# A change to a kernel

A Trainium2 kernel in raw Bass. Each change is traced through the code before it is run; then its result is given, and at the end why.

## The inputs

From the reference program:

~~~python
kernel_name = 'mk_macaron_d2_jaxref_r8_3e36d1'
~~~

The reference program's inputs, by name, type and shape:

~~~text
L0_attn_x: float32 [8, 256, 128]
L0_attn_Wqkv: float32 [384, 128]
L0_attn_Wout: float32 [128, 128]
L0_attn_bout: float32 [128]
L0_ffn_gate_w: float32 [128, 8]
L0_ffn_w1: float32 [8, 128, 512]
L0_ffn_w2: float32 [8, 512, 128]
L1_attn_W_q: float32 [128, 128]
L1_attn_b_q: float32 [128]
L1_attn_W_k: float32 [128, 128]
L1_attn_b_k: float32 [128]
L1_attn_W_v: float32 [128, 128]
L1_attn_b_v: float32 [128]
L1_attn_W_o: float32 [128, 128]
L1_attn_b_o: float32 [128]
L1_attn_rel_k_table: float32 [5, 8]
L1_attn_rel_v_table: float32 [5, 8]
L1_ffn_gate_W: float32 [8, 128]
L1_ffn_w1_e: float32 [8, 128, 512]
L1_ffn_w3_e: float32 [8, 128, 512]
L1_ffn_w2_e: float32 [8, 512, 128]
L1_ffn_w1_s: float32 [8, 128, 64]
L1_ffn_w3_s: float32 [8, 128, 64]
L1_ffn_w2_s: float32 [8, 64, 128]
~~~

## The kernel

This version passes the check below. Parts that the changes do not touch are left out, as marked.

~~~python
from contextlib import ExitStack
import numpy as np
import concourse.bass as bass
from concourse import mybir
FP32 = mybir.dt.float32
BF16 = mybir.dt.bfloat16
FP32R = mybir.dt.float32r
I32 = mybir.dt.int32
U32 = mybir.dt.uint32
ALU = mybir.AluOpType
ACT = mybir.ActivationFunctionType
AX = mybir.AxisListType
P = 128
B, S, D = 8, 256, 128
TPB = S // P
T = B * TPB
E = 8
F = 512
FT = F // P
NE = E + 1
SHARED = 0.5 * 0.5 / 8
GROUP = 4
TOP = 2
RING = 8
BLOCKS = (T * P * TOP + E * (P - 1)) // P
# ... lines 26 to 43 left out
class Net:
# ... lines 45 to 56 left out
        self.scores = ctx.enter_context(nc.psum_tensor("banks0to3", [P, 2, 2, 512], FP32))
        later = [ctx.enter_context(nc.psum_tensor(f"bank{n}", [P, 512], FP32)) for n in range(4, 8)]
        self.bank = [self.scores[:, n // 2, n % 2, :] for n in range(4)] + [b[:, :] for b in later]
# ... lines 60 to 77 left out
        views, at = {}, 0
# ... lines 79 to 84 left out
    def shared(self, name):
# ... lines 86 to 96 left out
    def fill(self, bank, many, columns=slice(0, 4 * P)):
        out = bank[:, columns]
        right = self.identb[:, :].unsqueeze(1).to_broadcast([P, out.shape[1] // P, P])
        for _ in range(many):
            self.nc.tensor.matmul(out, self.identb[:, :], right, start=True, stop=True, skip_group_check=True)
class Landed:
    def __init__(self, net, name, many):
        self.sem, self.base = net.shared(name)
        net.counts[name] = self.base + 16 * many
    def at(self, n):
        return self.base + 16 * n
class Chain:
    def __init__(self, eng, sem, base=0):
        self.eng, self.sem, self.base, self.n = eng, sem, base, 0
# ... lines 111 to 116 left out
class Tally:
    def __init__(self, net, name, per, turns=B):
        self.sem, self.base = net.shared(name)
        self.new = self.base == 0
        self.per = per
        net.counts[name] = self.base + turns * per
    def prime(self, eng):
        if self.new:
            eng.sem_inc(self.sem, 1)
    def at(self, n, k):
        return n * self.per + (self.base + k + 1)
class Spread:
    def __init__(self, net, name):
        self.net = net
# ... lines 131 to 137 left out
        net, v = self.net, self.net.nc.vector
# ... lines 139 to 149 left out
        at = slice(g * GROUP, (g + 1) * GROUP)
        v.tensor_scalar_add(net.vareps[:, at], net.mv[:, at, 1], EPS).then_inc(self.var_ready, 1)
    def gpsimd(self, pool, groups=range(T // GROUP)):
        net = self.net
# ... lines 154 to 160 left out
class Front:
    def __init__(self, net, name, gate_w, normed, early):
        self.net, self.gate_w, self.normed, self.early = net, gate_w, normed, early
# ... lines 164 to 171 left out
        self.lower = Tally(net, "front_lower", groups, 1)
# ... lines 173 to 181 left out
    def xn_ready(self, g):
        return (self.early_xn, g + 1) if g < self.early else (self.xn.sem, self.xn.at(0, g - self.early + 1))
    def lower_ready(self, g):
        return (self.early_lower, g + 1) if g < self.early else (self.lower.sem, self.lower.at(0, g - self.early + 1))
# ... lines 186 to 196 left out
        net = self.net
# ... lines 198 to 203 left out
    def early_copy(self, act, g):
        net, nc = self.net, self.net.nc
        act.wait_ge(self.early_xnT_psum, g + 1)
        nc.scalar.copy(net.xnT[:, self.columns(g)], net.bank[7])
        nc.scalar.copy(net.xnT_upper[:, self.columns(g)], net.bank[7]).then_inc(self.early_xnT, 1)
    def early_lower_part(self, pool, g):
        net, at = self.net, self.columns(g)
# ... lines 211 to 213 left out
    def early_logits(self, pe):
        pe.wait_ge(*self.net.gates_loaded)
        pe.wait_ge(self.early_xnT, self.early)
# ... lines 217 to 221 left out
        net = self.net
        return net.nc.tensor.matmul(net.bank[7][:, t * E:(t + 1) * E], net.xnT[:, t * P:(t + 1) * P], self.gate_w,
                                    start=True, stop=True)
    def vector(self, dve, chain, unit):
        net, v = self.net, self.net.nc.vector
        first, groups = self.early, T // GROUP
        def lower(g):
            at = self.columns(g)
            dve.wait_ge(self.xnT.sem, self.xnT.at(0, g - first + 1))
            v.tensor_tensor(net.xnT_lower[:, at], net.xnT[:, at], net.xnT_upper[:, at],
                            ALU.subtract).then_inc(self.lower.sem, 1)
# ... lines 233 to 257 left out
    def copies(self, act):
        net, nc = self.net, self.net.nc
        for g in range(self.early, T // GROUP):
            act.wait_ge(self.xnT_psum.sem, self.xnT_psum.at(0, g - self.early + 1))
            at = self.columns(g)
            nc.scalar.copy(net.xnT[:, at], self.bank_of(g))
            nc.scalar.copy(net.xnT_upper[:, at], self.bank_of(g)).then_inc(self.xnT.sem, 1)
    def exponentials(self, act):
        net = self.net
# ... lines 267 to 269 left out
        net = self.net
# ... lines 271 to 275 left out
    def group_logits(self, pe, g):
        pe.wait_ge(*self.net.gates_loaded)
        pe.wait_ge(self.xnT.sem, self.xnT.at(0, g - self.early + 1))
# ... lines 279 to 293 left out
    at = slice(t, t + 1)
    return ops.tensor_scalar(dst, net.x[:, at, :].rearrange("p a d -> p (a d)"), net.mv[:, at, 0],
                                       net.rstd[:, at], ALU.subtract, ALU.mult)
class ExpertChoice:
    def __init__(self, net, name, gate_w, w1, w2, loaded, weights=None, attention=None):
        self.net, self.gate_w, self.w1, self.w2, self.weights = net, gate_w, w1, w2, weights
        self.before = net.ready
# ... lines 301 to 313 left out
        self.turned = Tally(net, "choice_turned", 1, HALVES)
        self.routed = Tally(net, "choice_routed", 1, HALVES)
# ... lines 316 to 325 left out
        self.up = Tally(net, "choice_up", E, pairs)
        self.hidden = Tally(net, "choice_hidden", E, pairs)
        self.down = Tally(net, "choice_down", E, pairs)
# ... lines 329 to 332 left out
        net.ready = (self.added.sem, self.added.at(pairs, 0))
# ... lines 334 to 350 left out
        net, v, at = self.net, self.net.nc.vector, self.tiles_of(h)
# ... lines 352 to 358 left out
        net, v, at, chain = self.net, self.net.nc.vector, self.tiles_of(h), self.chains[h]
# ... lines 360 to 367 left out
        net, v = self.net, self.net.nc.vector
# ... lines 369 to 371 left out
        net, v, chain = self.net, self.net.nc.vector, self.chains[h]
# ... lines 373 to 376 left out
    def positions(self, dve, h):
        net, v, chain = self.net, self.net.nc.vector, self.chains[h]
# ... lines 379 to 382 left out
        chain.then_wait(v.tensor_tensor(net.posT[:, :], net.probT[:, :], net.leftT[:, :], ALU.mult))
        v.tensor_copy(net.posTb[h], net.posT[:, :]).then_inc(self.picked.sem, 1)
        assert chain.n == self.router_steps.per, chain.n
    def gates_and_positions(self, dve, h):
        net, v, at = self.net, self.net.nc.vector, self.tiles_of(h)
        dve.wait_ge(self.turned.sem, self.turned.at(h, 1))
# ... lines 389 to 391 left out
        ins.then_inc(self.routed.sem, 1)
        dve.wait_ge(self.routed.sem, self.routed.at(h, 1))
    def prime_vector(self, dve):
        for t in (self.xn, self.logit, self.router_steps, self.picked, self.routed, self.prepared,
                  self.spread, self.summed, self.added):
            t.prime(dve)
    def vector(self, dve):
        net, v = self.net, self.net.nc.vector
# ... lines 400 to 426 left out
        def spread(i, e):
            dve.wait_ge(self.bcast.sem, self.bcast.at(i, e // 2 + 1))
            dve.wait_ge(self.combined.sem, self.combined.at(i, max(e - 2, 0)))
            both = slice(e % 4, e % 4 + 2)
            v.tensor_scalar(net.back[:, both, :], net.bank[6].rearrange("p (a k) -> p a k", a=2),
                            net.number_col[:, :], None, ALU.is_equal).then_inc(self.spread.sem, 1)
        def add(i, e):
# ... lines 434 to 436 left out
            for q in range(4):
                t = i * 4 + q
                at = slice(t, t + 1) if isinstance(t, int) else bass.ds(t, 1)
                z = net.bank[4 + q // 2][:, (q % 2) * D:(q % 2 + 1) * D]
                if e == 0:
                    ins = v.tensor_scalar(net.acc[:, q, :], z, net.gate[:, at, e], None, ALU.mult)
                else:
                    ins = v.scalar_tensor_tensor(net.acc[:, q, :], z, net.gate[:, at, e], net.acc[:, q, :],
                                                 ALU.mult, ALU.add)
# ... lines 446 to 466 left out
        def experts(i, more):
# ... lines 468 to 492 left out
            at = slice(i * 4, i * 4 + 4) if isinstance(i, int) else bass.ds(i * 4, 4)
            v.scalar_tensor_tensor(net.x[:, at, :], net.accb[:, :, :], 0.5, net.x[:, at, :], ALU.mult,
# ... lines 495 to 497 left out
        net, g = self.net, self.net.nc.gpsimd
# ... lines 499 to 515 left out
    def later_pairs(self, pool):
        self.split_rows(pool, 2)
        self.split_rows(pool, 3)
        if self.weights:
# ... lines 520 to 522 left out
            for group in range(EARLY):
                front.early_rows(pool, group)
# ... lines 525 to 528 left out
    def copy_group(self, act, h, k):
        width = GROUP * P
        act.wait_ge(self.xnT_psum.sem, self.xnT_psum.at(h, k + 1))
        self.net.nc.scalar.copy(self.net.half_xnT[h][:, k * width:(k + 1) * width], self.bank_of(h, k)
                                ).then_inc(self.xnT.sem, 1)
    def exponentials(self, act, h):
        at = self.tiles_of(h)
# ... lines 536 to 538 left out
    def prime_scalar(self, act):
        for t in (self.xnT, self.exps, self.xgT, self.hidden, self.ycopied):
            t.prime(act)
    def scalar(self, act):
        net, nc = self.net, self.net.nc
# ... lines 544 to 547 left out
        def gathered(i):
            for b in range(2):
                act.wait_ge(self.gathered.sem, self.gathered.at(i, b + 1))
                nc.scalar.copy(net.xgT[:, :, b, :], net.bank[6 + b].rearrange("p (e k) -> p e k", e=E)
                               ).then_inc(self.xgT.sem, 1)
        def gelu(i, e):
            act.wait_ge(self.up.sem, self.up.at(i, e + 1))
            act.wait_ge(self.down.sem, self.down.at(i, max(e - 1, 0)))
            nc.scalar.activation(net.hid[:, e % 2, 0:4, :].rearrange("p f k -> p (f k)"), net.bank[e % 2],
                                 ACT.Gelu_apprx_tanh).then_inc(self.hidden.sem, 1)
        def results(i, e):
            act.wait_ge(self.down.sem, self.down.at(i, e + 1))
            act.wait_ge(self.combined.sem, self.combined.at(i, max(e - 1, 0)))
            nc.scalar.copy(net.y[:, e % 2, :], net.bank[2 + e % 2][:, 0:D]).then_inc(self.ycopied.sem, 1)
# ... lines 562 to 585 left out
        net = self.net
# ... lines 587 to 593 left out
    def router_logits(self, pe, h):
        net = self.net
        pe.wait_ge(*net.gates_loaded)
        pe.wait_ge(self.xnT.sem, self.xnT.at(h, 2))
        for t in range(HALF):
            if h and t == HALF // 2:
                net.fill(self.bank_of(h), 8, slice(P, 2 * P))
# ... lines 601 to 604 left out
        net = self.net
# ... lines 606 to 611 left out
    def turn_choice(self, pe, h):
        net = self.net
        pe.wait_ge(self.picked.sem, self.picked.at(h, 1))
        for k, src in enumerate((net.gateT, net.posT)):
# ... lines 616 to 618 left out
        ins.then_inc(self.turned.sem, 1)
    def prime_tensor(self, pe):
        for t in (self.xnT_psum, self.logits, self.probT_psum, self.turned, self.gathered, self.bcast,
                  self.up, self.down, self.combined):
            t.prime(pe)
    def tensor(self, pe):
        net, nc, mm = self.net, self.net.nc, self.net.nc.tensor.matmul
        if not self.before:
            pe.wait_ge(net.const, 4)
        if not self.before:
            net.fill(net.bank[7], 9)
            self.turn_group(pe, 0, 0)
            net.fill(net.bank[7], 5)
            self.turn_group(pe, 0, 1)
            net.fill(net.bank[7], 3)
            self.router_logits(pe, 0)
            net.fill(net.bank[7], 6)
            self.turn_probabilities(pe, 0)
            net.fill(net.bank[7], 26)
            self.turn_choice(pe, 0)
        net.fill(net.bank[0], 5)
        pe.wait_ge(self.routed.sem, self.routed.at(0, 1))
        pe.wait_ge(*self.loaded)
        def gather(i):
# ... lines 643 to 645 left out
            for b in range(2):
                for tt in range(TPB):
# ... lines 648 to 651 left out
                    mm(net.bank[6 + b], net.xnq_upper[:, q, :], pick, start=(tt == 0), stop=False)
                    ins = mm(net.bank[6 + b], net.xnq_lower[:, q, :], pick, start=False, stop=(tt == TPB - 1))
                ins.then_inc(self.gathered.sem, 1)
        def broadcast(i, e):
# ... lines 656 to 661 left out
            for k in range(2):
                ins = mm(net.bank[6][:, k * S:(k + 1) * S], net.rowsels[:, i % 2, (e + k) * P:(e + k + 1) * P],
                         net.posTb[i // 2], start=True, stop=True)
            ins.then_inc(self.bcast.sem, 1)
        def up(i, e):
            pe.wait_ge(self.hidden.sem, self.hidden.at(i, max(e - 1, 0)))
            for f in range(FT):
                ins = mm(net.bank[e % 2][:, f * P:(f + 1) * P], self.w1[:, e, f * P:(f + 1) * P],
                         net.xgT[:, e, :, :].rearrange("p b k -> p (b k)"), start=True, stop=True)
            ins.then_inc(self.up.sem, 1)
        def down(i, e):
            pe.wait_ge(self.hidden.sem, self.hidden.at(i, e + 1))
            pe.wait_ge(self.ycopied.sem, self.ycopied.at(i, max(e - 1, 0)))
            for f in range(FT):
                ins = mm(net.bank[2 + e % 2][:, 0:D], net.hid[:, e % 2, f, :], self.w2[:, e, f, :],
                         start=(f == 0), stop=(f == FT - 1))
            ins.then_inc(self.down.sem, 1)
        def combine(i, e):
# ... lines 680 to 682 left out
            for tt in range(TPB):
                for b in range(2):
                    rows = slice(CAP * b, CAP * (b + 1))
                    ins = mm(net.bank[4 + b][:, tt * D:(tt + 1) * D], net.back[rows, e % 4, tt * P:(tt + 1) * P],
                             net.y[rows, e % 2, :], start=True, stop=True)
            ins.then_inc(self.combined.sem, 1)
        def experts(i, more):
            for e in range(E + 2):
# ... lines 691 to 694 left out
                if e < E:
                    up(i, e)
                if 1 <= e <= E:
                    down(i, e - 1)
# ... lines 699 to 702 left out
                if i == 3 and e == E:
                    net.fill(net.bank[6], 5)
# ... lines 705 to 717 left out
def choice_buffers(net):
# ... lines 719 to 722 left out
    net.shared_upper = net.late_rounded[:, net.choice_at + CHOICE_WORDS - 2 * F:]
    net.rowsels = v["row_selectors"].rearrange("r (i m) -> r i m", i=2)
    net.posTb = [v["pick_number_T_bf16"][:, h * S:(h + 1) * S] for h in range(HALVES)]
    net.posT = v["pick_number_T"]
    front = net.kv2[:, :, :, :, :].rearrange("p a b c d -> p (a b c d)"), net.xnT
    net.half_normed = [f[:, 0:HALF * D].rearrange("p (t d) -> p t d", t=HALF) for f in front]
    net.half_xnT = [f[:, HALF * D:2 * HALF * D] for f in front]
    net.probT, net.leftT, net.gateT = v["prob_T"], v["left_T"], v["gate_T"]
    net.pos = v["pick_number"].rearrange("p (t e) -> p t e", e=E)
    net.y = v["pick_results"].rearrange("p (a d) -> p a d", a=2)
    net.xnq = net.prod2[:, :, :, :].rearrange("p a b d -> p (a b) d")
    net.pick = net.xnT_upper.rearrange("p (q e k) -> p q e k", q=4, e=E)
    parts = net.xnT_lower[:, 0:2 * 4 * D].rearrange("p (i q d) -> p i q d", i=2, q=4)
    net.xnq_upper, net.xnq_lower = parts[:, 0], parts[:, 1]
    third = net.choice_at // 3
    net.back = net.late[:, third:2 * third].rearrange("p (a k) -> p a k", a=4)
    net.xgT = net.late[:, 2 * third:3 * third].rearrange("p (e b k) -> p e b k", e=E, b=2)
    net.numbers = net.sb("numbers_row", [P, CAP])
    net.number_col = net.sb("numbers_column", [P, 1])
    net.choice_steps = net.sem("choice_constants_steps")
    net.choice_const = net.sem("choice_constants_ready")
def choice_constants(net, pool):
# ... lines 745 to 754 left out
    for i in range(2):
        part = view[:, i * E:(i + 1) * E, :, :]
        ins = g.affine_select(out=part, in_=part, compare_op=ALU.is_equal, fill=0.0, base=-2 * E * i,
                              pattern=[[-1, E], [-E, 2], [0, CAP]], channel_multiplier=1)
    ins.then_inc(net.choice_const, 1)
def token_buffers(net):
    v = net.carve(net.late[:, 0:net.choice_at + CHOICE_WORDS - 2 * F],
                  dict(normed=(P, T * D, FP32), block_T=(P, 2 * 2 * P, FP32), at_row=(P, RING * P, FP32),
                       in_block=(P, T * TOP * 2 * BLOCKS, FP32)))
    at = T * D
    net.normed_rows = v["normed"].rearrange("p (t d) -> p t d", t=T)
    net.back_rows = net.late[:, 0:T * TOP * D].rearrange("p (t k d) -> p t k d", t=T, k=TOP)
    after = T * D + 2 * 2 * P
    net.block_rows = net.late[:, after:after + FETCHED * D].rearrange("p (s d) -> p s d", s=FETCHED)
    net.block_T = net.late_rounded[:, at:at + 4 * P].rearrange("p (i s k) -> p i s k", i=2, s=2)
    net.at_row = v["at_row"].rearrange("p (s k) -> p s k", s=RING)
    net.in_block = v["in_block"].rearrange("p (c i b) -> p c i b", c=T * TOP, i=2)
    net.which_block = net.xnT[:, 0:T * TOP * BLOCKS].rearrange("p (c b) -> p c b", c=T * TOP)
    net.results = net.xnT[:, 0:SLOTS * D].rearrange("p (s d) -> p s d", s=SLOTS)
    net.hidden = net.hid[:, 0].rearrange("p (s f) k -> p s (f k)", s=2)
    net.hiddenT = net.hid[:, 1].rearrange("p (s f) k -> p s f k", s=2)
    net.place = net.sb("row_places", [P, T, TOP], U32)
    small = net.v[:, :, :, :].rearrange("p a b d -> p (a b d)")
    net.choice_gate = small[:, 0:32].rearrange("p (t k) -> p t k", k=TOP)
    net.choice_block = small[:, 32:64].rearrange("p (t k) -> p t k", k=TOP)
    net.choice_row = small[:, 64:96].rearrange("p (t k) -> p t k", k=TOP)
    net.choice_parts = small[:, 96:160].bitcast(U32).rearrange("p (i t k) -> p i t k", i=2, k=TOP)
    net.sorted = small[:, 160:160 + 2 * BLOCKS].rearrange("p (i b) -> p i b", i=2)
    net.source = small[:, 240:240 + BLOCKS].bitcast(U32)
    net.empty = small[:, 280:280 + BLOCKS]
    net.target = small[:, 320:320 + BLOCKS].bitcast(U32)
    net.chosen = net.sb("chosen_bf16", [P, T, E], BF16)
    net.blocks = net.sb("blocks_by_expert", [P, E])
    net.block_end = net.sb("block_ends", [P, E])
    net.expert_of = net.sb("expert_of_block", [1, BLOCKS], I32)
    net.before_it = net.sb("tokens_before", [P, P], BF16)
    net.every = net.sb("tokens_all", [P, P], BF16)
    net.resume = net.sb("scan_resume", [P, E, T])
    net.block_sizes = net.sb("block_sizes", [P, T])
    net.block_numbers = net.sb("block_numbers", [P, BLOCKS])
    net.row_numbers = net.sb("row_numbers", [P, P])
    net.choice_number = net.sb("choice_numbers", [P, T, TOP])
    net.token_steps = net.sem("token_constants_steps")
    net.token_const = net.sem("token_constants_ready")
def token_constants(net, pool):
# ... lines 800 to 807 left out
    g.iota(net.block_numbers[:, :], [[1, BLOCKS]], base=0, channel_multiplier=0,
           allow_small_or_imprecise_dtypes=True).then_inc(net.token_steps, 1)
    pool.wait_ge(net.token_steps, 1)
    g.affine_select(out=net.before_it[:, :], in_=net.before_it[:, :], compare_op=ALU.is_ge, fill=0.0, base=-1,
                    pattern=[[1, P]], channel_multiplier=-1)
    g.memset(net.resume[:, :, 0], 0.0).then_inc(net.token_const, 1)
class WeightSplit:
    def __init__(self, net, whole, lower, uppers, loaded):
        self.net, self.whole, self.lower_parts, self.uppers, self.loaded = net, whole, lower, uppers, loaded
        self.upper_made = [net.sem(f"weights_{w}_upper") for w in (1, 3)]
        self.lower_made = net.sem("weights_lower_parts")
    def upper(self, w, e):
        routed, shared = self.uppers
        return routed[w][:, e, :] if e < E else shared[:, w * F:(w + 1) * F]
    def round_upper(self, w, e):
        self.net.nc.scalar.copy(self.upper(w, e), self.whole[w][:, e, :]).then_inc(self.upper_made[w], 1)
    def make_lower(self, eng, ops, w, e):
        eng.wait_ge(self.upper_made[w], 1 if e == E else e + 2)
        ops.tensor_tensor(self.lower_parts[w][:, e, :], self.whole[w][:, e, :], self.upper(w, e),
                          ALU.subtract).then_inc(self.lower_made, 1)
class TokenChoice:
    def __init__(self, net, name, gate_w, w2, weights, expert=None):
        self.net, self.w2, self.weights = net, w2, weights
        self.before = net.ready
        self.late = LATE if expert else 0
        lead_units = 12 + self.late
        if expert:
            expert.heir = self
# ... lines 836 to 845 stand in the diff
        self.placed = Tally(net, "tokens_placed", T * TOP // RING, 1)
        self.at_row = Tally(net, "tokens_at_row", T * TOP // RING, 1)
        self.moved = Tally(net, "tokens_moved", T * TOP, 1)
        self.indexed = Tally(net, "tokens_indexed", 1, 1)
        self.experts = Tally(net, "tokens_block_experts", 1, 1)
# ... lines 851 to 860 stand in the diff
        self.stored = [Landed(net, f"rows_stored_{g}", 1) for g in range(T // GROUP)]
        self.fetched = [Landed(net, f"block_fetched_{s}", len(range(s, BLOCKS, FETCHED))) for s in range(FETCHED)]
        self.returned = [Landed(net, f"block_returned_{s}", len(range(s, BLOCKS, SLOTS))) for s in range(SLOTS)]
# ... lines 864 to 869 stand in the diff
        net = self.net
        rows = self.token_rows.rearrange("(t p) d -> p t d", p=P)
        for g, landed in enumerate(self.stored):
            at = slice(g * GROUP, (g + 1) * GROUP)
            sp.wait_ge(*self.front.xn_ready(g))
            sp.dma_start(rows[:, at, :], self.front.rows(g)).then_inc(landed.sem, 16)
        for slot, landed in enumerate(self.returned):
            sp.wait_ge(landed.sem, landed.at(len(range(slot, BLOCKS, SLOTS))))
        results = self.result_rows.rearrange("(t p k) d -> p t (k d)", p=P, k=TOP)
        for g, landed in enumerate(self.back):
            at = slice(g * GROUP, (g + 1) * GROUP)
            sp.dma_start(net.back_rows[:, at, :, :].rearrange("p t k d -> p t (k d)"), results[:, at, :]
                         ).then_inc(landed.sem, 16)
    def prime_vector(self, dve):
        for t in (self.front.xn, self.front.lower, self.front.logit, self.router_steps, self.selected, self.placed,
                  self.experts, self.gated, self.out, self.rows_lower, self.at_row, self.indexed, self.added):
            t.prime(dve)
    def vector(self, dve):
        net, v = self.net, self.net.nc.vector
        if self.before:
            dve.wait_ge(*self.before)
        else:
            dve.wait_ge(net.const, 4)
        chain = Chain(dve, self.router_steps.sem, self.router_steps.at(0, 0))
# ... lines 894 to 900 stand in the diff
            dve.wait_ge(self.rows_upper.sem, self.rows_upper.at(0, b + 1))
            v.tensor_tensor(net.block_T[:, 1, b % 2, :], net.bank[7][:, 0:P], net.block_T[:, 0, b % 2, :],
# ... lines 903 to 912 stand in the diff
            if turn:
                dve.wait_ge(self.returned[slot].sem, self.returned[slot].at(turn))
            v.tensor_scalar(net.results[:, slot, :], y, net.sorted[:, 1, n:n + 1], None,
                            ALU.mult).then_inc(self.out.sem, 1)
        def step(i):
            if i + 1 < len(self.units):
                gated(i + 1)
            ahead = i + 2 - self.first_block
            if 0 <= ahead < BLOCKS:
# ... lines 922 to 930 left out
        def unit(i):
            if i < 0:
                gated(0)
# ... lines 934 to 936 left out
        self.front.vector(dve, chain, lambda: gated(0))
# ... lines 938 to 945 left out
        assert chain.n == self.router_steps.per, chain.n
        for i in range(late + 8, len(self.units) + 1):
            step(i)
        groups = T // GROUP
        for g in range(groups):
            at = slice(g * GROUP, (g + 1) * GROUP)
# ... lines 952 to 957 left out
    def add_back(self, dve, g, steps):
        net, at = self.net, slice(g * GROUP, (g + 1) * GROUP)
# ... lines 960 to 963 left out
    def token_choice(self, dve, chain, unit):
        net, v = self.net, self.net.nc.vector
# ... lines 966 to 980 left out
        chain.then_wait(v.tensor_scalar(net.left[:, :, :], net.left[:, :, :], 0.0, 0.25, ALU.is_lt, ALU.mult))
        chain(v.tensor_tensor(net.gate[:, :, :], net.left[:, :, :], net.prob[:, :, :], ALU.mult))
# ... lines 983 to 986 left out
        chain.then_wait(v.tensor_tensor_scan(temp[1], net.resume[:, :, :].rearrange("p e t -> p (e t)"), temp[0], 0.0,
                                             ALU.mult, ALU.add))
# ... lines 989 to 995 left out
        chain.then_wait(v.scalar_tensor_tensor(by_expert[0], net.blocks[:, :].unsqueeze(2).to_broadcast([P, E, T]),
                                               float(P), by_expert[0], ALU.mult, ALU.add))
# ... lines 998 to 1000 left out
        chain.then_wait(v.tensor_tensor(by_tile[1], by_tile[1], taken[:, :, :], ALU.mult))
        later, both = net.rmax, net.rsum
# ... lines 1003 to 1013 left out
        chain.then_wait(v.tensor_tensor(by_tile[2], by_tile[2], net.gate[:, :, :], ALU.mult))
# ... lines 1015 to 1018 left out
    def in_blocks(self, dve, chain, r):
        net, v = self.net, self.net.nc.vector
        at, every = slice(r * RING, (r + 1) * RING), [P, RING, BLOCKS]
# ... lines 1022 to 1024 left out
        v.tensor_tensor(net.in_block[:, at, 0, :], net.which_block[:, at, :], flat(net.choice_number), ALU.mult)
        v.tensor_tensor(net.in_block[:, at, 1, :], net.which_block[:, at, :], flat(net.choice_gate),
                        ALU.mult).then_inc(self.placed.sem, 1)
    def block_experts(self, dve, chain):
        net, v = self.net, self.net.nc.vector
        after = net.accb[0:1, :, :].rearrange("p a d -> p (a d)")[:, 0:BLOCKS * E].rearrange("p (n e) -> p n e", e=E)
        chain.then_wait(v.tensor_tensor(after, net.block_numbers[0:1, :].unsqueeze(2).to_broadcast([1, BLOCKS, E]),
                                        net.block_end[0:1, :].unsqueeze(1).to_broadcast([1, BLOCKS, E]), ALU.is_ge))
        number = net.acc[0:1, 0, 0:BLOCKS]
        chain.then_wait(v.reduce_sum(number, after, AX.X))
        v.tensor_scalar(net.expert_of[:, :], number, float(E - 1), float(F), ALU.min,
                        ALU.mult).then_inc(self.experts.sem, 1)
    def block_sources(self, dve, chain):
        net, v = self.net, self.net.nc.vector
        dve.wait_ge(self.moved.sem, self.moved.at(1, 0))
        chain.then_wait(v.tensor_copy(net.sorted[:, :, :].rearrange("p i b -> p (i b)"),
                                      net.bank[7][:, 3 * P:3 * P + 2 * BLOCKS]))
        choice = net.sorted[:, 0, :]
        chain(v.tensor_scalar(net.empty[:, :], choice, 0.0, float(NOWHERE), ALU.is_equal, ALU.mult))
# ... lines 1044 to 1047 left out
    def gpsimd(self, pool):
        net, g = self.net, self.net.nc.gpsimd
        self.front.spread.gpsimd(pool, range(self.front.early, T // GROUP))
        def fetch(b):
            slot = b % FETCHED
            if b >= FETCHED:
                pool.wait_ge(self.rowsT.sem, self.rowsT.at(0, b - FETCHED + 1))
            source = bass.IndirectOffsetOnAxis(ap=net.source[:, b:b + 1], axis=0)
            g.indirect_dma_start(net.block_rows[:, slot, :], None, self.token_rows, source
                                 ).then_inc(self.fetched[slot].sem, 16)
        for landed in self.stored:
            pool.wait_ge(landed.sem, landed.at(1))
        pool.wait_ge(self.indexed.sem, self.indexed.at(0, 1))
        for b in range(FETCHED):
# ... lines 1062 to 1068 stand in the diff
            if b + FETCHED < BLOCKS:
                fetch(b + FETCHED)
    def prime_scalar(self, act):
        for t in (self.front.xnT, self.front.exps, self.act, self.hidT, self.rows_upper):
            t.prime(act)
    def scalar(self, act):
        net, nc = self.net, self.net.nc
        if not self.front.early:
            self.front.copies(act)
            self.front.exponentials(act)
        def silu(i):
            act.wait_ge(self.up.sem, self.up.at(0, 2 * i + 1))
# ... lines 1081 to 1089 stand in the diff
            if b >= 2:
                act.wait_ge(self.up.sem, self.up.at(0, 2 * (self.first_block + b - 2) + 2))
            nc.scalar.copy(net.block_T[:, 0, b % 2, :], net.bank[7][:, 0:P]).then_inc(self.rows_upper.sem, 1)
        silu(0)
        for i in range(len(self.units) + 1):
            if i >= 1:
                hidden_T(i - 1)
            if i + 1 < len(self.units):
                silu(i + 1)
            if self.front.early and i == 0:
                self.front.copies(act)
            if self.front.early and i == 1:
                self.front.exponentials(act)
            ahead = i + 2 - self.first_block
            if 0 <= ahead < BLOCKS:
                rows_upper(ahead)
    def prime_tensor(self, pe):
        for t in (self.front.xnT_psum, self.front.logits, self.counted, self.up, self.turned, self.down, self.rowsT,
                  self.moved):
            t.prime(pe)
    def tensor(self, pe):
        net, nc, mm = self.net, self.net.nc, self.net.nc.tensor.matmul
        if not self.before:
            pe.wait_ge(net.const, 4)
        if not self.front.early:
# ... lines 1115 to 1117 left out
        expert = {}
        def count():
# ... lines 1120 to 1122 left out
            mm(net.bank[7][:, P:2 * P], net.before_it[:, :], chosen, start=True, stop=True)
            mm(net.bank[7][:, 2 * P:3 * P], net.every[:, :], chosen, start=True,
               stop=True).then_inc(self.counted.sem, 1)
        def halves(w, i):
            kind, n = self.units[i]
            if kind == "shared":
                return self.weights.upper(w, E), self.weights.lower_parts[w][:, E, :]
            at = bass.ds(expert[i], F)
            return (self.weights.uppers[0][w].rearrange("p e f -> p (e f)")[:, at],
                    self.weights.lower_parts[w][:, :, :].rearrange("p e f -> p (e f)")[:, at])
        def up(i):
# ... lines 1134 to 1150 stand in the diff
            expert[self.first_block + b] = nc.tensor.value_load(net.expert_of[0:1, b:b + 1], min_val=0,
                                                                max_val=(E - 1) * F)
        def turn_rows(b):
            slot = b % FETCHED
            pe.wait_ge(self.fetched[slot].sem, self.fetched[slot].at(b // FETCHED + 1))
            pe.wait_ge(self.rows_lower.sem, self.rows_lower.at(0, b))
# ... lines 1157 to 1165 stand in the diff
                                          net.hidden[:, i % 2, f * P:(f + 1) * P], net.ident[:, :])
# ... lines 1167 to 1181 stand in the diff
                pe.wait_ge(self.placed.sem, self.placed.at(0, c // RING + 1))
                pe.wait_ge(self.at_row.sem, self.at_row.at(0, c // RING + 1))
            mm(net.bank[7][:, 3 * P:3 * P + 2 * BLOCKS], net.at_row[:, c % RING, :],
               net.in_block[:, c, :, :].rearrange("p i b -> p (i b)"), start=(c == 0),
               stop=(c == T * TOP - 1)).then_inc(self.moved.sem, 1)
        up(0)
        for i in range(len(self.units) + 1):
            if i + 1 < len(self.units):
                up(i + 1)
            if i == self.late + 1:
                count()
            if self.front.early and i == 0:
                net.fill(net.bank[6], 13)
# ... lines 1195 to 1200 stand in the diff
                turn_rows(ahead)
            if i >= 1:
                down(i - 1)
            if i < len(self.units):
# ... lines 1205 to 1211 stand in the diff
VS = 32
ST = 32
CH = P // ST
SHIFT = slice(3 * HD, 3 * HD + 2)
CODE = 5
MASKED = slice(3 * HD + 2, 3 * HD + 2 + CODE)
SCALE = float(HD) ** -0.5
class Attention:
    def __init__(self, net, name, rel, w, expert=None):
        self.net, self.name, self.rel, self.w = net, name, rel, w
        self.before = net.ready
        self.follow = None
        self.expert = expert
        if expert:
            expert.next = self
        self.pairs = ((0, 0), (1, 0), (1, 1)) if rel else ((0, 0), (1, 1))
        self.units = [(qt, kt, u) for qt, kt in self.pairs for u in range(2)]
        self.query_units = [(qt, kt, 1 - u) for qt, kt, u in self.units]
        nu = len(self.units)
        self.units_first = sum(1 for qt, _, _ in self.units if qt == 0)
# ... lines 1232 to 1265 left out
    def permute(self, copy, dst, src, back=False):
        if self.rel:
            return copy(dst[:, 0:S], src[:, 0:S])
        for tt in range(TPB):
            runs = ((slice(tt * P, tt * P + 120), slice(tt * 120, tt * 120 + 120)),
                    (slice(tt * P + 120, tt * P + 128), slice(240 + tt, 255 + tt, 2)))
            for patched, natural in runs:
                to, fro = (natural, patched) if back else (patched, natural)
                ins = copy(dst[:, to], src[:, fro])
# ... lines 1275 to 1283 left out
    def normalise(self, dve, n):
        net, v = self.net, self.net.nc.vector
        dve.wait_ge(self.xnT_psum.sem, self.xnT_psum.at(n, 0))
        for tt in range(TPB):
            t = n * TPB + tt
            ins = v.tensor_scalar(net.xn[:, tt, :], net.x[:, t, :], net.mv[:, t:t + 1, 0], net.rstd[:, t:t + 1],
                                  ALU.subtract, ALU.mult)
# ... lines 1291 to 1306 left out
    def vector(self, dve):
# ... lines 1308 to 1310 left out
        if not self.expert:
# ... lines 1312 to 1315 left out
        def normalise(n):
            if self.expert and n == 2 * (T // GROUP - 1):
# ... lines 1318 to 1343 left out
        def special_scores(n, b, chain):
# ... lines 1345 to 1347 left out
            for tt in range(TPB):
                ins = v.tensor_tensor(net.prod[:, tt, :, :], net.kv2[:, b, tt, :, 0:D],
                                      net.qk[:, 0, tt, :].unsqueeze(1).to_broadcast([P, 2, D]), ALU.mult)
# ... lines 1351 to 1355 left out
        def special_values(n, b, chain):
            sp = net.sp[:, b]
            dve.wait_ge(self.pspecial.sem, self.pspecial.at(n, 1))
            if self.rel:
                for tt in range(TPB):
                    v2 = net.kv2[:, b, tt, :, D:2 * D].rearrange("p b (h d) -> p b h d", d=HD)
                    ins = v.tensor_tensor(net.prod2[:, tt, :, :].rearrange("p b (h d) -> p b h d", d=HD), v2,
                                          sp[:, tt, :, :].unsqueeze(3).to_broadcast([P, 2, H, HD]), ALU.mult)
# ... lines 1364 to 1367 left out
            else:
                chain.then_wait(v.tensor_scalar(net.spsum[:, :, :], sp[:, :, 0, :], 12.0, None, ALU.mult))
# ... lines 1370 to 1374 left out
        def maximum(n, b, chain):
            dve.wait_ge(self.amax.sem, self.amax.at(n, len(self.units)))
# ... lines 1377 to 1384 left out
            chain.then_wait(v.tensor_scalar(net.mneg[:, :, :], m, -1.0, None, ALU.mult))
            high, low = (net.qs_rounded[:, b, :, :, SHIFT.start + i] for i in range(2))
            chain.then_wait(v.tensor_copy(high, net.mneg[:, :, :]))
            v.tensor_tensor(low, net.mneg[:, :, :], high, ALU.subtract).then_inc(self.mparts.sem, 1)
# ... lines 1389 to 1393 left out
        def finish(n, qt, chain):
# ... lines 1395 to 1407 left out
            v.tensor_tensor(o, src, share, ALU.mult).then_inc(self.attended.sem, 1)
        def add(n):
            dve.wait_ge(self.y.sem, self.y.at(n, 1))
            dve.wait_ge(self.biased.sem, self.biased.at(n, 1))
            at = slice(n * TPB, (n + 1) * TPB) if isinstance(n, int) else bass.ds(n * TPB, TPB)
# ... lines 1413 to 1427 left out
        def first():
            if not self.expert:
# ... lines 1430 to 1436 left out
            for g in () if self.expert else range(1, T // GROUP):
                self.spread.vector(dve, g)
            self.spread.wait(dve, 1 if self.expert else T // GROUP - 1)
# ... lines 1440 to 1442 left out
            if self.expert:
                self.spread.vector(dve, T // GROUP - 1)
                self.spread.wait(dve, 2)
        def project_and_maximise(n, b, with_max=True, with_front=True, early=lambda: None):
            most = len(self.units)
# ... lines 1448 to 1454 left out
            if with_max:
                special_scores(n, b, fronts[n])
                assert fronts[n].n == self.front_steps.per, fronts[n].n
            some(1)
            early()
# ... lines 1460 to 1467 left out
            if with_max:
                longest = chain_of(self.max_steps, n)
                maximum(n, b, longest)
                assert longest.n == self.max_steps.per, longest.n
        def step(n, b, with_max, with_front):
# ... lines 1473 to 1484 left out
            def early():
# ... lines 1486 to 1489 left out
            project_and_maximise(n + 1, 1 - b, with_max, with_front, early)
# ... lines 1491 to 1500 left out
            assert back.n == self.back_steps.per, back.n
# ... lines 1502 to 1525 left out
    def scalar(self, act):
        net, nc = self.net, self.net.nc
        def normed(n):
            act.wait_ge(self.xnT_psum.sem, self.xnT_psum.at(n, 1))
            self.permute(nc.scalar.copy, net.xnTb[:, 1:1 + S], net.bank[4][:, 0:S]).then_inc(self.xnT.sem, 1)
        def stacked(n, b, groups):
            for g in groups:
                dst = (net.qT[:, 0], net.kT[:, b, 0], net.qT[:, 1], net.kT[:, b, 1])[g]
                act.wait_ge(self.stackT.sem, self.stackT.at(n, g + 1))
                nc.scalar.copy(dst.rearrange("p j t -> p (j t)"), net.bank[4 + g % 2]).then_inc(self.qkT.sem, 1)
        def projected(n, b, tt):
# ... lines 1537 to 1542 left out
            nc.scalar.copy(net.qk[:, :, tt, :], main[:, 0:2 * D].rearrange("p (i d) -> p i d", i=2))
            nc.scalar.copy(net.v[:, b, tt, :], main[:, 2 * D:3 * D]).then_inc(self.proj_read.sem, 1)
        def shifted_queries(n):
            for tt in range(TPB):
                act.wait_ge(self.stackTm.sem, self.stackTm.at(n, tt + 1))
                nc.scalar.copy(net.qTm[:, tt].rearrange("p j t -> p (j t)"), net.scores[:, 1, tt, :]
# ... lines 1549 to 1553 left out
        def exponentials(n, after):
            for i in range(len(self.units)):
# ... lines 1556 to 1565 left out
        def by_head(n, qt):
            act.wait_ge(self.pv.sem, self.pv.at(n, (self.units_first, len(self.units))[qt]))
            nc.scalar.copy(net.pvT[:, qt, :], net.bank[6 + qt]).then_inc(self.pvT.sem, 1)
        def turned(n):
            act.wait_ge(self.oT_psum.sem, self.oT_psum.at(n, 1))
            self.permute(nc.scalar.copy, net.oT[:, :], net.bank[5][:, S:2 * S], back=True).then_inc(self.oT.sem, 1)
# ... lines 1572 to 1581 left out
        def step(n, b, with_max, with_front):
# ... lines 1583 to 1587 left out
            if not (isinstance(n, int) and n == 0):
                after[0].append(lambda: turned(n - 1))
# ... lines 1590 to 1601 left out
            if not with_max:
                turned(n)
# ... lines 1604 to 1608 left out
    def tensor(self, pe):
        net, nc, mm = self.net, self.net.nc, self.net.nc.tensor.matmul
        w = self.w
        nu = len(self.units)
        pe.wait_ge(net.att_const, 1)
        pe.wait_ge(*w["loaded"])
        if self.expert:
            pe.wait_ge(self.expert.summed.sem, self.expert.summed.at(B // 2 - 1, E))
        def mask_scores(slot, mask):
            for r in range(2 if mask is not None else 0):
                mm(net.scores[:, slot, r, :], net.identb[:, :], mask.unsqueeze(1).to_broadcast([P, CH, P]), start=True,
                   stop=False, skip_group_check=True)
        def score_head(slot, left, right, u, masked, c, r):
            rows = slice(ST * (2 * u + r), ST * (2 * u + r + 1))
            return mm(net.scores[:, slot, r, c * P:(c + 1) * P], left[rows, c, :], right[rows, c, :],
                      start=not masked, stop=(not masked or c == CH - 1), skip_group_check=True)
# ... lines 1625 to 1630 left out
        def project(n, tt):
            pe.wait_ge(self.xnT.sem, self.xnT.at(n, 1))
            pe.wait_ge(self.proj_read.sem, self.proj_read.at(n, tt))
            ins = mm(net.bank[4][:, 0:3 * D], net.xnTb[:, 1 + tt * P:1 + (tt + 1) * P], w["qkv"],
                     start=True, stop=True)
            if self.rel:
                if tt == 0 and not (isinstance(n, int) and n < 3):
                    pe.wait_ge(self.added.sem, self.added.at(n - 3, 1))
                ins = mm(net.bank[5][:, 0:2 * D], net.xnTb[:, tt * P:(tt + 1) * P], w["qkv"][:, D:3 * D],
# ... lines 1640 to 1801 left out
def attention_buffers(net):
    sb = net.sb
    net.xnTb = sb("normed_T_batch", [P, 1 + S])
    block, lower = net.sb_twice("attention_front", [P, 9 * S])
# ... lines 1806 to 1848 left out
def attention_constants(net, block_gpsimd):
# ... lines 1850 to 1871 left out
    chain.then_wait(g.affine_select(out=net.member[:, 120:128], in_=net.member[:, 120:128], compare_op=ALU.is_equal,
                                    fill=0.0, base=-6, pattern=[[0, 8]], channel_multiplier=1))
    pool.wait_ge(net.biases, 9 * 16)
    far = net.add_far
    chain.then_wait(g.tensor_scalar(far[:, 0:D], net.bias[:, 0:D], SCALE, None, ALU.mult))
# ... lines 1877 to 2054 left out
~~~

## The check

Each version is built for the chip and then run in the instruction-level simulator with its race detector on. The run must end, and the outputs must be finite and agree with the reference within bounds. A version can fail by a data race, a semaphore race, a deadlock, NaN or inf, wrong values, a read of memory that it has not written, or a refusal by the build. The simulator fills memory that was never written with NaN and refuses most reads of bytes that still belong to an earlier tile. The race detector takes semaphore waits and drains, with what follows from them, as order. Queue order serves between TensorE's matmuls and transposes, except in the row-tile case below; on another engine it does not order a compute instruction's write after an earlier compute instruction's read, whatever the distance. It also counts as data races, when nothing orders them, two engines on one PSUM bank and 32-partition quadrant, reads included; two matmuls from different row tiles of one tiling mode into one bank and quadrant; and two Pool instructions in which different Q7 cores both read or both write the same 16 partitions, the cores being counted from each operand's start partition. A wait on an engine's compute instruction covers its earlier compute instructions. Most reads of SBUF or PSUM bytes last written under another tensor's name are refused, padding included.

## Change 1, to the kernel above

~~~diff
--- before.py
+++ after.py
@@ -836,10 +836,14 @@
         self.front = Front(net, name, gate_w, net.normed_rows, EARLY if expert else 0)
         self.token_rows = net.nc.dram_tensor(f"{name}_normed", (T * P, D), FP32).ap()
         self.result_rows = net.nc.dram_tensor(f"{name}_results", (T * P * TOP, D), FP32).ap()
+        assert T // GROUP * FT == T
         lead = [("shared", t) for t in range(lead_units)]
         self.units = lead + [("routed", b) for b in range(BLOCKS)] + [("shared", t) for t in range(lead_units, T)]
         n = len(self.units)
         self.first_block = lead_units
+        self.last_of_run = [kind == "routed" or i + 1 == n or m % FT == FT - 1 or self.units[i + 1][0] == "routed"
+                            for i, (kind, m) in enumerate(self.units)]
+        outs = sum(self.last_of_run)
         self.router_steps = Tally(net, "tokens_router_steps", 43, 1)
         self.selected = Tally(net, "tokens_selected", 1, 1)
         self.counted = Tally(net, "tokens_counted", 1, 1)
@@ -851,10 +855,10 @@
         self.up = Tally(net, "tokens_up", 2 * n, 1)
         self.act = Tally(net, "tokens_silu", n, 1)
         self.gated = Tally(net, "tokens_gated", n, 1)
-        self.turned = Tally(net, "tokens_turned", n, 1)
-        self.hidT = Tally(net, "tokens_hidden_T", n, 1)
+        self.turned = Tally(net, "tokens_turned", BLOCKS, 1)
+        self.hidT = Tally(net, "tokens_hidden_T", BLOCKS, 1)
         self.down = Tally(net, "tokens_down", n, 1)
-        self.out = Tally(net, "tokens_out", n, 1)
+        self.out = Tally(net, "tokens_out", outs, 1)
         self.rowsT = Tally(net, "tokens_rows_T", BLOCKS, 1)
         self.rows_upper = Tally(net, "tokens_rows_upper", BLOCKS, 1)
         self.rows_lower = Tally(net, "tokens_rows_lower", BLOCKS, 1)
@@ -864,6 +868,8 @@
         self.back = [Landed(net, f"results_back_{g}", 1) for g in range(T // GROUP)]
         self.added = Tally(net, "tokens_added", 2 * (T // GROUP), 1)
         net.ready = (self.added.sem, self.added.at(1, 0))
+    def outs_before(self, i):
+        return sum(self.last_of_run[:i])
     def group_done(self, g):
         return self.added.sem, self.added.at(0, (3, 5, 7, 8)[g])
     def sync(self, sp):
@@ -894,7 +900,12 @@
         def gated(i):
             dve.wait_ge(self.act.sem, self.act.at(0, i + 1))
             dve.wait_ge(self.up.sem, self.up.at(0, 2 * i + 2))
-            dve.wait_ge(self.turned.sem, self.turned.at(0, max(i - 1, 0)))
+            if i >= 2:
+                kind, n = self.units[i - 2]
+                if kind == "shared":
+                    dve.wait_ge(self.down.sem, self.down.at(0, i - 1))
+                else:
+                    dve.wait_ge(self.turned.sem, self.turned.at(0, n + 1))
             v.tensor_tensor(net.hidden[:, i % 2, :], net.sil[:, i % 2, :], net.bank[2 + i % 2],
                             ALU.mult).then_inc(self.gated.sem, 1)
         def rows_lower(b):
@@ -903,10 +914,14 @@
                             ALU.subtract).then_inc(self.rows_lower.sem, 1)
         def out(i):
             kind, n = self.units[i]
-            y = net.bank[5 + i % 2][:, 0:D]
+            if not self.last_of_run[i]:
+                return
+            bank = net.bank[5 + self.outs_before(i) % 2]
+            y = bank[:, 0:D]
             dve.wait_ge(self.down.sem, self.down.at(0, i + 1))
             if kind == "shared":
-                v.scalar_tensor_tensor(net.x[:, n, :], y, SHARED, net.x[:, n, :], ALU.mult,
+                at = net.x[:, n // FT * GROUP:(n // FT + 1) * GROUP, :]
+                v.scalar_tensor_tensor(at, bank.rearrange("p (t d) -> p t d", t=GROUP), SHARED, at, ALU.mult,
                                        ALU.add).then_inc(self.out.sem, 1)
                 return
             slot, turn = n % SLOTS, n // SLOTS
@@ -1062,7 +1077,7 @@
             fetch(b)
         for b in range(BLOCKS):
             slot = b % SLOTS
-            pool.wait_ge(self.out.sem, self.out.at(0, self.first_block + b + 1))
+            pool.wait_ge(self.out.sem, self.out.at(0, self.outs_before(self.first_block + b + 1)))
             target = bass.IndirectOffsetOnAxis(ap=net.target[:, b:b + 1], axis=0)
             g.indirect_dma_start(self.result_rows, target, net.results[:, slot, :], None,
                                  bounds_check=T * P * TOP - 1, oob_is_err=False).then_inc(self.returned[slot].sem, 16)
@@ -1081,9 +1096,13 @@
             act.wait_ge(self.gated.sem, self.gated.at(0, max(i - 1, 0)))
             nc.scalar.activation(net.sil[:, i % 2, :], net.bank[i % 2], ACT.Silu).then_inc(self.act.sem, 1)
         def hidden_T(i):
-            act.wait_ge(self.turned.sem, self.turned.at(0, i + 1))
-            act.wait_ge(self.down.sem, self.down.at(0, max(i - 1, 0)))
-            nc.scalar.copy(net.hiddenT[:, i % 2, :, :].rearrange("p f k -> p (f k)"), net.bank[4]
+            kind, n = self.units[i]
+            if kind == "shared":
+                return
+            act.wait_ge(self.turned.sem, self.turned.at(0, n + 1))
+            if n >= 2:
+                act.wait_ge(self.down.sem, self.down.at(0, i - 1))
+            nc.scalar.copy(net.hiddenT[:, n % 2, :, :].rearrange("p f k -> p (f k)"), net.bank[4]
                            ).then_inc(self.hidT.sem, 1)
         def rows_upper(b):
             act.wait_ge(self.rowsT.sem, self.rowsT.at(0, b + 1))
@@ -1134,17 +1153,23 @@
             kind, n = self.units[i]
             pe.wait_ge(self.gated.sem, self.gated.at(0, max(i - 1, 0)))
             if kind == "shared":
-                pe.wait_ge(*self.front.lower_ready(n // GROUP))
-                high, low = (part[:, n * P:(n + 1) * P] for part in (net.xnT_upper, net.xnT_lower))
+                pe.wait_ge(*self.front.lower_ready(n // FT))
+                group, f = slice(n // FT * GROUP * P, (n // FT + 1) * GROUP * P), slice(n % FT * P, (n % FT + 1) * P)
+                high, low = net.xnT_upper[:, group], net.xnT_lower[:, group]
             else:
                 pe.wait_ge(self.rows_lower.sem, self.rows_lower.at(0, n + 1))
                 high, low = net.block_T[:, 0, n % 2, :], net.block_T[:, 1, n % 2, :]
             for w in range(2):
                 bank = net.bank[2 * w + i % 2]
                 upper, lower = halves(w, i)
-                mm(bank, high, upper, start=True, stop=False)
-                mm(bank, high, lower, start=False, stop=False)
-                mm(bank, low, upper, start=False, stop=True).then_inc(self.up.sem, 1)
+                if kind == "shared":
+                    mm(bank, upper[:, f], high, start=True, stop=False)
+                    mm(bank, upper[:, f], low, start=False, stop=False)
+                    mm(bank, lower[:, f], high, start=False, stop=True).then_inc(self.up.sem, 1)
+                else:
+                    mm(bank, high, upper, start=True, stop=False)
+                    mm(bank, high, lower, start=False, stop=False)
+                    mm(bank, low, upper, start=False, stop=True).then_inc(self.up.sem, 1)
         def read_expert(b):
             if b == 0:
                 pe.wait_ge(self.experts.sem, self.experts.at(0, 1))
@@ -1157,9 +1182,10 @@
             nc.tensor.transpose(net.bank[7][:, 0:P], net.block_rows[:, slot, :],
                                 net.ident[:, :]).then_inc(self.rowsT.sem, 1)
         def turn_hidden(i):
-            pe.wait_ge(self.hidT.sem, self.hidT.at(0, i))
-            if self.front.early and i == 1:
-                net.fill(net.bank[4], 12)
+            kind, n = self.units[i]
+            if kind == "shared":
+                return
+            pe.wait_ge(self.hidT.sem, self.hidT.at(0, n))
             pe.wait_ge(self.gated.sem, self.gated.at(0, i + 1))
             for f in range(FT):
                 ins = nc.tensor.transpose(net.bank[4][:, f * P:(f + 1) * P],
@@ -1167,15 +1193,23 @@
             ins.then_inc(self.turned.sem, 1)
         def down(i):
             kind, n = self.units[i]
-            pe.wait_ge(self.hidT.sem, self.hidT.at(0, i + 1))
-            pe.wait_ge(self.out.sem, self.out.at(0, max(i - 1, 0)))
+            result = self.outs_before(i)
+            bank = net.bank[5 + result % 2]
+            pe.wait_ge(self.out.sem, self.out.at(0, max(result - 1, 0)))
+            if kind == "shared":
+                pe.wait_ge(self.gated.sem, self.gated.at(0, i + 1))
+                begins = i == 0 or self.last_of_run[i - 1]
+                for q in range(GROUP):
+                    ins = mm(bank[:, q * D:(q + 1) * D], net.hidden[:, i % 2, q * P:(q + 1) * P],
+                             self.w2[:, E, n % FT, :], start=(begins and q == 0),
+                             stop=(self.last_of_run[i] and q == GROUP - 1), skip_group_check=True)
+                ins.then_inc(self.down.sem, 1)
+                return
+            pe.wait_ge(self.hidT.sem, self.hidT.at(0, n + 1))
+            w2 = self.w2[:, :, :, :].rearrange("p e f d -> p (e f d)")
             for f in range(FT):
-                if kind == "shared":
-                    w2 = self.w2[:, E, f, :]
-                else:
-                    w2 = self.w2[:, :, :, :].rearrange("p e f d -> p (e f d)")[:, bass.ds(expert[i] + f * D, D)]
-                ins = mm(net.bank[5 + i % 2][:, 0:D], net.hiddenT[:, i % 2, f, :], w2, start=(f == 0),
-                         stop=(f == FT - 1))
+                ins = mm(bank[:, 0:D], net.hiddenT[:, n % 2, f, :], w2[:, bass.ds(expert[i] + f * D, D)],
+                         start=(f == 0), stop=(f == FT - 1))
             ins.then_inc(self.down.sem, 1)
         def move(c):
             if c % RING == 0:
@@ -1195,6 +1229,7 @@
                 self.front.turn(pe, T // GROUP - 1)
             if self.front.early and i == 1:
                 self.front.group_logits(pe, T // GROUP - 1)
+                net.fill(net.bank[4], 12)
             ahead = i + 2 - self.first_block
             if 0 <= ahead < BLOCKS:
                 read_expert(ahead)
@@ -1205,7 +1240,7 @@
                 turn_hidden(i)
             r = i - 4 - self.late
             if r == 0:
-                net.fill(net.bank[i % 2], 6)
+                net.fill(net.bank[4], 6)
             if 0 <= r < T * TOP // RING:
                 for c in range(r * RING, (r + 1) * RING):
                     move(c)
~~~

### Trace

1. Diff hunks in order.
   - Constructor: asserts `T // GROUP * FT == T`, adds `last_of_run` and `outs`.
   - Tallies: `turned` and `hidT` shrink from n to BLOCKS, `out` from n to `outs`. `outs_before` is added.
   - `gated`: the wait protecting `net.hidden[:, i % 2]` becomes `down` or `turned`, by the kind of unit i-2.
   - `out`: runs once per run, on bank `5 + outs_before(i) % 2`, over four tiles of `net.x`.
   - Pool: the `out` count is changed.
   - `hidden_T`, `turn_hidden`: routed units only, slot `n % 2`, bank 4.
   - `up`: shared units swap their operands, banks 0 to 3.
   - `down`: shared units accumulate over a run in bank 5 or 6.
   - Fills: the one of 6 moves to bank 4; the one of 12, already on bank 4, moves out of `turn_hidden` to after `group_logits`.

2. Sizes. T = 16, and BLOCKS = (4096 + 1016) // 128 = 39. The assert gives 4 * 4 = 16. With late = 0 the lead is units 0..11, routed 12..50, shared 51..54 (m = 12..15). Runs end at i = 3, 7, 11, every routed unit, and 54, so outs = 3 + 39 + 1 = 43. If LATE were 2, m = 12, 13 would end at i = 13 because the next unit is routed, and m = 14, 15 would form another run. Each adds its partial sum to `net.x`, so the total stands.

3. Shared mathematics. `mm(bank, upper[:, f], high)` has lhsT [128 D, 128 f] and rhs [128 D, 512 tokens], giving [128 f, 512 tokens], 2 KiB, one bank. The three products upper·high, upper·low and lower·high are the earlier three. Unit n covers group n // 4 and slice n % 4. `lower_ready(n // FT)` asks for the group read, so the tokens exist. `down` takes `hidden[:, i % 2, q*P:(q+1)*P]` as [f, tokens] against `w2[:, E, n % FT, :]` as [f, D], giving tokens × D in columns q*D. `hidden` and `hiddenT` are views of one tensor `net.hid`, so the dtype pairing with `w2` is one that was already built. Shapes and sums agree.

4. Do four column groups with one start flag accumulate properly? At i = 0, q = 0 has start=True and clears the bits of all bank 5; q = 1, 2, 3 find clear bits and overwrite. Units 1..3 have start=False and add. The Trainium skill (PSUM page) gives exactly that: first_mm only on the first matmul in the bank, later groups on disjoint columns. At i = 4, `last_of_run[3]` begins afresh in bank 6. At i = 51, `last_of_run[50]` is true. Inside a run the printed PE code writes bank 7, banks 0 to 3 and bank 4; the `fill(net.bank[6], 13)` is at i = 0, before result 1. `skip_group_check=True` is passed on every shared matmul.

5. Banks 5 and 6 against `out`. Result r waits `out.at(0, max(r-1, 0))`, so results 0..r-2 have been read, which includes the last user of that parity. Middle: unit 12 is result 3, bank 6, waits for two outs; result 1 was its last user. Last: unit 54 is result 42, bank 5, waits for 41. The DVE read waits `down.at(0, i + 1)`, after all four q of the last unit. This closes for reads in both directions.

6. `net.hidden` slot reuse. `gated(i)` overwrites what unit i-2 left. For shared, `down.at(0, i - 1)` counts units 0..i-2; for routed, `turned.at(0, n + 1)` counts its block. For i = 0, 1 no such wait stays, but `up.at(0, 2 * i + 2)` is a PE wait that covers earlier PE readers. `hiddenT[:, n % 2]` waits `down.at(0, i - 1)` for n ≥ 2. At n = 0, 1 no unit of this layer read it, and the turned wait covers earlier PE reads. Bank 4 is rewritten after `hidT.at(0, n)`, n copies.

7. Counts. turned and hidT get 39 increments each, `out` 43. The primes still name them, and later bases come from `net.counts`, so they match. Pool waits `outs_before(first_block + b + 1)`: b = 0 gives 3 + 1 = 4, and b = 38 gives 42. Both name the out that filled the slot.

8. Does the later `gated` wait deadlock? `gated(i + 1)` now needs down(i-1), issued in PE trip i, where earlier turn_hidden(i-1) in trip i-1 was enough. The PE loop and the DVE loop both run to `len(self.units)`, so a step's out must be unit i-1, which needs that same down; the lines are omitted. Between the two in `step` only `rows_lower(ahead)` appears. PE trip i before down(i-1) asks for gated(i), and in `turn_rows(ahead)` for rows_lower up to block ahead-1, made in step i-1. Trip 12: `turn_rows(2)` needs blocks 0 and 1, block 1 from step 11. Trip 13's up(14) needs block 2 from step 12, after gated(13), which needs down(11) in trip 12. No cycle there.

9. `count()` in trip late+1 waits inside PE before down(late). gated(late+2) would need that down. The step holding it also holds out(late), which needed that same down in the old code, so it cannot have stood before the selection. The skipped shared outs only loosen order.

10. Fills. At i = 1 `fill(net.bank[4], 12)` follows `group_logits`, which waits `xnT` of group 3; this follows the ACT copies and the DVE normalisation after previous adds, hence previous readers of bank 4. Logits themselves go to bank 7 in the printed matmul. At i = 4 + late bank 4 is still unused, since routed units start at 12 + late; the old target bank i % 2 would now be live, and it is no longer used.

11. New operand: `scalar_tensor_tensor` reads one PSUM input [P, 4, 128] and x from SBUF, and writes SBUF fp32. One tensor input from PSUM is legal. Each group of x is written no earlier than its tiles were. If a group is split, the down waits carry the earlier out's completion through PE.

12. Omitted lines 922 to 963 might name `out` by a unit count, but the printed lines show no such wait. Ranking: no fault is established. The riskiest access is the four-column accumulation in banks 5 and 6, closed by `start=(begins and q == 0)` and `out.at(0, max(result - 1, 0))`. The forecast is a pass.

Verdict before the run: it passes the check (chance of passing: 82 in 100).

### Result

The version passed the check. It also gave the right result on a Trainium2 chip.

## Why change 1 passed

A near version failed with a data race:

~~~text
PsumBankConflict: PSUM bank conflict (core 0): PE WRITE(banks0to3) and the earlier Activation READ(banks0to3) both use PSUM bank 1, partitions 0-31, and nothing orders them: the earlier instruction is Activation instruction #389 and engine PE is only synchronized with Activation instructions through #388.
Prior Instruction I-5368 : ACT Activation wait:S[tokens_gated]>=5 out=[dt.float32@silu_gate_set+512:[[1024, 128], [1, 512]]] in=[dt.float32@banks0to3_set+512:[[2048, 128], [1, 512]], 0, 1, 0] func=ActivationFunctionType.Silu  update:S[tokens_silu]++1
[cut]
~~~

From that version to this one:

~~~diff
--- before.py
+++ after.py
@@ -1241,5 +1241,5 @@
             r = i - 4 - self.late
             if r == 0:
-                net.fill(net.bank[i % 2], 6)
+                net.fill(net.bank[4], 6)
             if 0 <= r < T * TOP // RING:
                 for c in range(r * RING, (r + 1) * RING):
~~~

The tight place is what `turn_hidden` used to order. Its `gated.at(0, i + 1)` put PE behind the product of unit i, and `gated(i)` itself waits for `silu(i)`. For shared units `turn_hidden` now returns at once. Before the fill of trip i, only the waits of `up(i + 1)` and `down(i - 1)` remain, both `gated.at(0, i)`, which covers units up to i-1.

The near version still ran `net.fill(net.bank[i % 2], 6)`. The message shows an Activation Silu reading bank 1 after `tokens_gated>=5`. With base 0 that is `silu(5)`: `at(0, 4)` is 5. The matching fill is likely in trip 5, so `late` is likely 1. `down(4)` covers `silu(4)`, and `silu(5)` is one later, as in "only synchronized with Activation instructions through #388" against #389. That reader and PE share bank 1, partitions 0-31.

`net.fill(net.bank[4], 6)` holds because shared units no longer use bank 4, and the routed turns begin only at unit `12 + late`. The ACT copies before the trip-1 fill are covered by the `xnT` wait of `group_logits`. The rule on bank and quadrant comes from the check and the PSUM page. The accumulation in banks 5 and 6 rests on one start per run and on the `out` wait.

The trace in hindsight. The forecast was right. Step 10 decided the fills: it saw that the old target `bank[i % 2]` "would now be live". It did not name the lost `gated.at(0, i + 1)` that had ordered it.

Step 8 is false in "PE trip i before down(i-1) asks for gated(i)": `up(i + 1)` and `down(i - 1)` both wait for `gated.at(0, i)`, units 0 to i-1. The conclusion of no cycle stands. Step 4's "`skip_group_check=True` is passed on every shared matmul" holds for `down` only; the shared matmuls of `up` do not pass it. Step 11's "Each group of x is written no earlier than its tiles were" fails where a group is split: with `late` 1, the run that ends at m = 12 already writes tiles 13 to 15, which the old code wrote only at their own units after the routed ones.

Steps 8 and 9 leaned on left-out lines for the place of `out` in `step`, step 10 for earlier bank 4 users; the pass settles these doubts. The counts of steps 2, 5 and 7 are right for the assumed `late` of 0. If `late` is 1, outs are 3 + 1 + 39 + 1 = 44.

To carry over. When a change drops a wait for some units, look at every later access on that engine, warm-up fills included, and check that the remaining waits cover the last reader of its PSUM bank.
